# A change to a kernel

A Trainium2 kernel in raw Bass. Each change is traced through the code before it is run; then its result is given, and at the end why.

## The inputs

From the reference program:

~~~python
kernel_name = 'mk_prb_d1_jaxref_r8_047af4'
~~~

The reference program's inputs, by name, type and shape:

~~~text
L0_attn_x: float32 [2, 1024, 128]
L0_attn_qkv_w: float32 [384, 128]
L0_attn_qkv_b: float32 [384]
L0_attn_out_w: float32 [128, 128]
L0_attn_out_b: float32 [128]
L0_ffn_ew: float32 [6, 3]
L0_ffn_act_w: float32 [6]
L0_ffn_We: float32 [20, 128, 128]
L0_ffn_be: float32 [20, 128]
L0_ffn_Wq: float32 [6, 128, 128]
L0_ffn_Wk: float32 [6, 128, 128]
L0_ffn_Wv: float32 [6, 128, 128]
L0_ffn_Wo: float32 [6, 128, 128]
L0_ffn_ln_g: float32 [128]
L0_ffn_ln_b: float32 [128]
~~~

## The kernel

This version passes the check below. Parts that the changes do not touch are left out, as marked.

~~~python
import concourse.bass as bass
from concourse import mybir
from contextlib import ExitStack
F32 = mybir.dt.float32
BF16 = mybir.dt.bfloat16
ACT = mybir.ActivationFunctionType
ALU = mybir.AluOpType
AX = mybir.AxisListType
D = 128
NB, S = 2, 1024
T = NB * S
TT = T // 128
TB = S // 128
CH = 512
NCH = S // CH
HA, DA = 16, 8
HB, DB = 8, 16
NODES, PREV = 6, 5
UP = 8
RING = 4
STAGES = 4
KROW = 96
MROW = KROW
KALL = KROW + 3
STRIP = 32
GQ = 256
VW = 32
LROW = 16
SCALE_A, SCALE_B = DA ** -0.5, DB ** -0.5
# ... lines 30 to 33 left out
def edges():
    first, out = 0, []
    for c in range(NODES):
# ... lines 37 to 40 left out
KEY_TILES = {"A": [[0], [1, 7], [2, 6], [3, 5], [4]], "B": [[j] for j in range(TB)]}
N_TILES = {kind: len(KEY_TILES[kind]) for kind in "AB"}
N_PROBS = {"A": 5, "B": 4}
MT_SLOT = {"A": 1, "B": 3}
def key_tiles(kind, i):
    out, at = [], 0
    for j in KEY_TILES[kind][i]:
        q0 = 128 * j if kind == "A" else 0
        out.append((j, at, q0))
        at += S - q0
    return out
def query_tiles(kind, i):
    if kind == "B":
        return [(i, 0, S)]
    return [(TB - 1 - j, at, at + S - q0) for j, at, q0 in key_tiles(kind, i)]
def width(kind, i):
    return query_tiles(kind, i)[-1][2]
def pieces(kind, i):
    return [(lo, min(lo + CH, width(kind, i))) for lo in range(0, width(kind, i), CH)]
# ... lines 60 to 72 stand in the diff
            (4, 4): ("va", 2), (5, 2): ("va", 3)}
KINDS = ["A0", "AL", "AZ", "B0", "BL", "BE", "T"]
TIMES = {"A0": 1, "AL": NB * HA // UP - 2, "AZ": 1, "B0": 1, "BL": (NODES - 1) * NB, "BE": 1, "T": 1}
EXTRA = {"A0": START_AT, "AL": {}, "AZ": PREP_A_AT, "B0": PREP_AT, "BL": {**NODE_AT, **PREP_AT},
# ... lines 77 to 86 stand in the diff
    if which is None:
        return None
    turns = [0, 2, 3, 5, 6] if which == "A" and kind[0] != "A" else list(range(N_TILES[which]))
    return turns.index(turn) if turn in turns else None
def which_turns(kind):
    return "A" if kind[0] == "A" else "B"
def kind_at(kind, k, lag):
    if k - lag >= 0:
        return None if kind == "T" else kind[0]
    return {"A0": None, "AL": "A", "AZ": "A", "B0": "A", "BL": "B", "BE": "B", "T": "B"}[kind]
class Count:
    def __init__(self, **per):
        self.per = {k: per.get(k, 0) for k in KINDS}
    def before(self, kind, r):
        n = sum(self.per[x] * TIMES[x] for x in KINDS[:KINDS.index(kind)])
        return n + r * self.per[kind] if TIMES[kind] > 1 and self.per[kind] else n
    def after(self, kind, r):
        return self.before(kind, r) + self.per[kind]
# ... lines 105 to 108 left out
PHASES = Count(A0=1, AL=1, AZ=1, B0=1, BL=1, BE=1)
# ... lines 110 to 112 left out
PREPS = Count(AZ=1, B0=1, BL=1)
PREP_STEPS = Count(**{k: len(EXTRA[k]) for k in ("AZ", "B0", "BL")})
NODE_PHASES = Count(BL=1)
NORMS = Count(B0=NB, BL=1, BE=1, T=1)
CUR_COPIES = Count(BL=4)
# ... lines 118 to 120 left out
def added(kind, r, k):
    if k < -3:
        return ADDED.before(kind, r) - (N_TILES[kind_at(kind, 0, 3)] if kind_at(kind, 0, 3) else 0)
    return ADDED.before(kind, r) + steps_before(kind, k + 3, 2)
def piece_no(kind, k, j):
    which = kind_at(kind, k, 2)
    return pieces_before(kind, k) + sum(len(pieces(which, t)) for t in range(j))
def prep_no(kind, what, w):
    return [v for _, v in sorted(EXTRA[kind].items())].index((what, w)) + 1
def dual_attention_kernel(nc, x, w_qk, w_va, w_oa, b_a, out_b, cos, sin, ew, act_w, we_t, we_q,
                          be, wq, wk, wv, wo, ln_g, ln_b, out):
    ctx = ExitStack()
    with ctx:
# ... lines 134 to 139 left out
        qk_dram = {"A": nc.dram_tensor("dram_qk_a", (2, 6, NB * HA * DA, S), BF16).ap(),
                   "B": nc.dram_tensor("dram_qk_b", (2, 6, NB * HB * DB, S), BF16).ap()}
        raw_dram = {"A": nc.dram_tensor("dram_raw_a", (NB * HA, 128, GQ), F32).ap(),
                    "B": nc.dram_tensor("dram_raw_b", (NB * HB, 128, GQ), F32).ap()}
        rec_dram = {"A": nc.dram_tensor("dram_rec_a", (NB, HA, S), F32).ap(),
                    "B": nc.dram_tensor("dram_rec_b", (NB, HB, S), F32).ap()}
        srcT = sb("srcT", [128, NODES * T])
# ... lines 147 to 150 left out
        probs = [sb(f"probs{s}", [128, S]) for s in range(N_PROBS["B"])]
        vtok_a = sb("vtok_a", [128, TT * D])
        vtok_b = sb("vtok_b", [128, NB * TB * D])
        comp = sb("comp", [128, NODES * 5 * D])
        cur = sb("cur", [128, 4 * D])
# ... lines 156 to 159 left out
        ctx_a = sb("ctx_a", [128, T])
        table = sb("table", [128, 2 * S])
        ctx_b = sb("ctx_b", [128, S])
        rec_b = sb("rec_b", [128, S])
        vsrc = sb("vsrc", [128, S])
        full = [sb(f"full{s}", [128, CH]) for s in range(STAGES)]
        parts = [sb(f"parts{s}", [128, 3, CH], BF16) for s in range(STAGES)]
# ... lines 167 to 171 left out
        rope = [sb(f"rope{s}", [128, CH]) for s in range(2)]
# ... lines 173 to 176 left out
        ones_row = sb("ones_row", [1, 128])
        ewb = sb("ewb", [128, NODES * 3])
        actb = sb("actb", [128, NODES])
        be_sb = sb("be_sb", [128, NODES * 3])
        vbias = sb("vbias", [128, NODES * 3])
        row_o = sb("row_o", [1, 128])
        row_n = sb("row_n", [1, 128])
# ... lines 184 to 189 left out
        zeros = sb("zeros", [128, CH])
        fin = sb("fin", [128, T])
        raw_w = srcT[:, 2 * T:5 * T]
        we_t_sb = raw_w[:, 0:NODES * 3 * D]
        we_q_sb = raw_w[:, NODES * 3 * D:NODES * 4 * D]
        w4_sb = raw_w[:, NODES * 4 * D:NODES * 8 * D]
        xn = fin
        exps = {"B": probs, "A": probs + [rec_b]}
        s1 = [pb(f"s1_{n}", [128, S]) for n in range(2)]
        s2 = [pb(f"s2_{n}", [128, CH]) for n in range(2)]
        cps = pb("cps", [128, CH])
        misc = pb("misc", [128, CH])
        sems = ("wqk_in wa_in wb_in dve_const pool_const ln_stats ln_pow xn_ready xt_ps xt_sb dve_order rot_ps rot_done "
                "rope_full rope_hi rope_res rope_mid a_low va_ps va_sb comp_ps comp_sb wo_ready bias_ps bias_used x_ready "
                "cur_ready s1_ready max_done max_parts "
                "mt_ready mrow_sb s2_ready exp_done pv_done ctx_sb vs_ready prep_ps prep_full parts_done v_ready "
                "node_ready vsrc_in sums_in ctx_in rec_ready rec_out rec_in ctx_ready last_ctx xa_ps xa_done fin_ps fin_sb "
                "fin_stats fin_pow out_ready stored")
        (wqk_in, wa_in, wb_in, dve_const, pool_const, ln_stats, ln_pow, xn_ready, xt_ps, xt_sb, dve_order, rot_ps, rot_done,
         rope_full, rope_hi, rope_res, rope_mid, a_low, va_ps, va_sb, comp_ps, comp_sb, wo_ready, bias_ps,
         bias_used, x_ready, cur_ready, s1_ready, max_done,
         max_parts, mt_ready, mrow_sb, s2_ready, exp_done, pv_done, ctx_sb, vs_ready, prep_ps, prep_full,
         parts_done, v_ready, node_ready, vsrc_in, sums_in, ctx_in, rec_ready, rec_out, rec_in, ctx_ready, last_ctx, xa_ps,
         xa_done, fin_ps, fin_sb, fin_stats, fin_pow, out_ready, stored) = [sem(n) for n in sems.split()]
        x_in = [sem(f"x_in{n}") for n in range(NB)]
        qk_in = [sem(f"qk_in{n}") for n in range(RING)]
        ctx_out = [sem(f"ctx_out{n}") for n in range(2)]
        written = sem("written")
        a_written = [sem(f"a_written{n}") for n in range(STAGES)]
        half = [s1[n // 2][:, n % 2 * CH:(n % 2 + 1) * CH] for n in range(4)]
        misc_rows = misc[MROW:KALL, :].bitcast(BF16)
        def need(eng, s, value):
# ... lines 222 to 235 stand in the diff
        def head_row(kind, r, k, b):
            if kind[0] == "A" or kind == "B0" and k < 0:
                return {"A0": 0, "AL": r * UP + UP, "AZ": 3 * UP, "B0": 4 * UP}[kind] + k
            here = {"B0": 0, "BL": b * -1 + 1, "BE": 1, "T": 0}[kind]
            other = {"B0": 1, "BL": b, "BE": 0, "T": 1}[kind]
            return here * HB + k if 0 <= k < UP else other * HB + k % UP
        block = ctx.enter_context(nc.Block())
        @block.sync
        def _(sp):
# ... lines 245 to 261 left out
            sp.dma_start(we_q_sb.rearrange("p (n d) -> p n d", n=NODES),
                         we_q.rearrange("n p d -> p n d")).then_inc(wb_in, 16)
            for n, w in enumerate((wq, wk, wv, wo)):
                sp.dma_start(w4_sb[:, n * NODES * D:(n + 1) * NODES * D].rearrange("p (n d) -> p n d", n=NODES),
# ... lines 266 to 268 left out
            def write_parts(which, n, rows, op, w, done, parts_ready, only=(0, 1, 2)):
                for part in only:
                    lo, hi, step = (Q_ROWS, K_ROWS)[op][part]
                    groups = len(range(lo, hi, step))
                    sp.wait_ge(*parts_ready[part])
                    sp.dma_start(qk_dram[which][op, lo:hi:step, rows, w * CH:(w + 1) * CH
                                                ].rearrange("r p s -> p r s"),
                                 parts[n % STAGES][:, part:part + 1, :].broadcast_to([128, groups, CH])
                                 ).then_inc(done, 16)
            def write_a(n, only=(0, 1, 2)):
                b, w, op = n // (2 * NCH), n // 2 % NCH, n % 2
                write_parts("A", n, slice(b * 128, (b + 1) * 128), op, w, a_written[n % STAGES],
# ... lines 281 to 289 left out
            def load_unit(kind, r, k, b):
                which = "B" if kind[0] == "B" or (kind, k) == ("AZ", UP) else "A"
                row = 0 if (kind, k) == ("AZ", UP) else head_row(kind, r, k, b)
                dims, slot = (DA, DB)[which == "B"], k % RING
                if k < UP:
                    need(sp, pv_done, added(kind, r, k - RING))
                else:
                    need(sp, written, 4 * 3 * 16 * PREPS.after(kind, r))
                for op, dst in ((0, qs[slot]), (1, ks[slot])):
                    sp.dma_start(dst[0:6 * dims, :],
                                 qk_dram[which][op, :, bass.ds(row * dims, dims), :]
# ... lines 301 to 304 left out
            def store(n):
                t0, tiles = FINISH[n]
                sp.wait_ge(out_ready, n + 1)
                sp.dma_start(out.rearrange("(t p) d -> p t d", p=128)[:, t0:t0 + tiles, :],
                             fin[:, t0 * D:(t0 + tiles) * D].rearrange("p (t d) -> p t d", d=D)).then_inc(stored, 16)
            def norm_batches(kind, b):
                return {"B0": [0, 1], "BL": [b], "BE": [0], "T": [1]}.get(kind, [])
            def read_before(kind, r, b, which_of, what):
                which, heads, width = ("A", HA, DA) if kind == "B0" else ("B", HB, DB)
                cols = heads * S // 128
                for n in which_of:
                    batch = norm_batches(kind, b)[n]
                    raw = raw_dram[which][bass.ds(batch * heads, heads), :, :]
                    if what == "sums":
                        sp.dma_start(sums[:, n * cols:(n + 1) * cols],
                                     raw[:, LROW:128:VW, :].rearrange("h g (a n) -> h g a n", n=cols)
                                     ).then_inc(sums_in, 16)
                        continue
                    dst = ctx_a[:, n * S:(n + 1) * S] if which == "A" else ctx_b
                    for g in range(S // GQ):
                        sp.dma_start(dst[:, g * GQ:(g + 1) * GQ], raw[:, g * VW:g * VW + width, :]
                                     ).then_inc(ctx_in, 16)
            def spread_reciprocals(kind, r, b):
                which, heads, width = ("A", HA, DA) if kind == "B0" else ("B", HB, DB)
                cols = heads * S // 128
                sp.wait_ge(rec_ready, NORMS.after(kind, r))
# ... lines 331 to 336 stand in the diff
                    src = rec_dram[which][bass.ds(batch, 1), :, :].rearrange("o h n -> (o h) n")
                    sp.dma_start(dst, src.unsqueeze(1).broadcast_to([heads, width, S])).then_inc(rec_in, 16)
            def phase(kind, r, c, b):
                ph = PHASES.before(kind, r)
                for k in range(STEPS[kind]):
                    u = UP * ph + k
                    if k < UP - 1 and kind != "T":
                        load_unit(kind, r, k + 1, b)
                    if kind_at(kind, k, 3):
                        sp.wait_ge(ctx_sb, u - 2)
                        sp.dma_start(raw_dram[kind_at(kind, k, 3)][bass.ds(head_row(kind, r, k - 3, b), 1), :, :
                                                                   ].rearrange("o p n -> (o p) n"),
                                     csb[(k - 3) % 2][:, :]).then_inc(ctx_out[(k - 3) % 2], 16)
                    if k in READ_AT.get(kind, {}):
                        for s in ctx_out if k == 2 else ():
                            sp.wait_ge(s, 16 * (UP // 2) * ph)
                        sp.wait_ge(prep_ps, PREP_STEPS.before(kind, r))
                        if kind == "T":
                            sp.wait_ge(fin_ps, 2)
# ... lines 356 to 361 stand in the diff
                        write_a(2 * NCH + k - 3)
                    if kind == "A0" and k == UP - 1:
                        for s in a_written:
                            sp.wait_ge(s, 2 * 3 * 16)
                    if kind in PREPARES and k == 5:
                        need(sp, node_ready, 2 * NODE_PHASES.after(kind, r))
                        need(sp, prep_ps, PREP_STEPS.before(kind, r))
                        sp.dma_start(vsrc[:, :], srcT[:, bass.ds((c + 1) // 2 * T + b * S, S)]
# ... lines 370 to 382 stand in the diff
            for s in ctx_out:
                sp.wait_ge(s, 16 * UP // 2 * (NB * HA // UP + NODES * NB))
            sp.wait_ge(written, 4 * 3 * 16 * NODES * NB)
            sp.wait_ge(rec_out, 16 * NORMS.after("T", 0))
        @block.gpsimd
        def _(pool):
            pl = nc.gpsimd
# ... lines 390 to 398 left out
            for n in range(NB):
# ... lines 400 to 406 left out
            pl.memset(ones_row[:, :], 1.0).then_inc(pool_const, 1)
# ... lines 408 to 434 left out
            def phase(kind, r, c, b):
                ph = PHASES.before(kind, r)
                for k in range(STEPS[kind]):
                    u = UP * ph + k
                    if kind_at(kind, k, 1):
                        v, nm, mp = u - 1, neg_max[(k - 1) % 2], mparts[(k - 1) % 2]
                        pool.wait_ge(max_done, MAXIMA.before(kind, r) + (steps_before(kind, k, 0) if k else 0))
# ... lines 442 to 450 left out
                    if kind != "T":
                        which = kind[0]
                        dims = (DA, DB)[which == "B"]
                        batch = {"A0": 0, "AL": r, "AZ": 1, "B0": 0, "BL": b * -1 + 1, "BE": 1}[kind]
                        head = {"AL": (r * -1 + 1) * UP, "AZ": UP}.get(kind, 0) + k
                        need(pool, pv_done, added(kind, r, k - RING))
                        if kind in ("A0", "AL") and k == 0:
                            pool.wait_ge(va_sb, TT // 4 if kind == "AL" else TB // 4)
                        if which == "B":
                            pool.wait_ge(v_ready, NCH * PREPS.before(kind, r))
                        src = (vtok_a, vtok_b)[which == "B"][:, :].rearrange("p (t d) -> p t d", d=D)
                        pl.tensor_copy(vs[k % RING][:, :, 0:dims],
                                       src[:, bass.ds(batch * TB, TB), bass.ds(head * dims, dims)]
# ... lines 464 to 473 left out
                    if kind == "A0" and k == UP - 1:
                        pool.wait_ge(comp_sb, 3 * NODES)
                        pool.wait_ge(bias_used, 2)
                        pl.tensor_copy(cur[:, 0:2 * D], comp[:, 0:2 * D]).then_inc(cur_ready, 1)
                        pl.tensor_copy(cur_bias[:, 0:2], bias_b[:, 0:2]).then_inc(cur_ready, 1)
                    if kind == "BL" and k == 0:
                        pool.wait_ge(mrow_sb, u - 1)
                        pl.tensor_tensor(cur[:, 0:2 * D], comp[:, bass.ds(c * 5 * D, 2 * D)], zeros[:, 0:2 * D],
                                         ALU.add).then_inc(cur_ready, 1)
                        pl.tensor_copy(cur[:, 2 * D:4 * D], comp[:, bass.ds(c * 5 * D - 2 * D, 2 * D)]
                                       ).then_inc(cur_ready, 1)
                        pl.tensor_copy(cur_bias[:, 0:2], bias_b[:, bass.ds(c * 3, 2)]).then_inc(cur_ready, 1)
                        pl.tensor_copy(cur_bias[:, 2:3], bias_b[:, bass.ds(c * 3 - 1, 1)]).then_inc(cur_ready, 1)
                    if kind == "T" and k == 0:
                        deviations(0)
                    if k == NORM_AT.get(kind):
                        pool.wait_ge(rec_in, 16 * NORMS.after(kind, r))
                        pool.wait_ge(ctx_in, 16 * (S // GQ) * NORMS.after(kind, r))
                        if kind == "B0":
                            for n in range(NB):
                                pl.tensor_tensor(ctx_a[:, n * S:(n + 1) * S], ctx_a[:, n * S:(n + 1) * S],
                                                 table[:, n * S:(n + 1) * S], ALU.mult).then_inc(ctx_ready, 1)
                        else:
                            pl.tensor_tensor(ctx_b[:, :], ctx_b[:, :], rec_b[:, :], ALU.mult).then_inc(ctx_ready, 1)
                    for n in CUT_AT[kind].get(k, []):
                        g = 4 * PREPS.before(kind, r) + n
                        f, p = full[n % STAGES], parts[n % STAGES]
                        pool.wait_ge(prep_full, g + 1)
                        pl.tensor_tensor(p[:, 0, :], f[:, :], zeros[:, :], ALU.add).then_inc(parts_done, 1)
                        pool.wait_ge(parts_done, 4 * g + 1)
                        pl.tensor_tensor(f[:, :], f[:, :], p[:, 0, :], ALU.subtract).then_inc(parts_done, 1)
                        pool.wait_ge(parts_done, 4 * g + 2)
# ... lines 506 to 512 stand in the diff
        def _(act):
            def transposed(g):
                act.wait_ge(xt_ps, g + 1)
                nc.scalar.copy(srcT[:, g * CH:(g + 1) * CH], half[g]).then_inc(xt_sb, 1)
            def high_part(n):
                act.wait_ge(rope_full, n + 1)
                need(act, a_written[n % STAGES], 3 * 16 * (n // STAGES))
# ... lines 520 to 523 left out
            def values_a(g):
                act.wait_ge(va_ps, g + 1)
                nc.scalar.copy(vtok_a[:, g * CH:(g + 1) * CH], half[2 + g]).then_inc(va_sb, 1)
            def products(n):
                for w in range(3):
                    act.wait_ge(comp_ps, n + 1)
                    nc.scalar.activation(comp[:, (5 * n + w) * D:(5 * n + w + 1) * D],
# ... lines 531 to 545 left out
            for n in range(2, NODES):
                products(n)
            def phase(kind, r, c, b):
                ph = PHASES.before(kind, r)
                for k in range(STEPS[kind]):
                    u = UP * ph + k
                    for i in range(TURNS[kind]):
# ... lines 553 to 555 left out
                        which = kind_at(kind, k, 2)
                        j = step_at(kind, which, i)
                        if j is not None:
                            x0 = PIECES.before(kind, r) + piece_no(kind, k, j)
                            scale = (SCALE_A, SCALE_B)[which == "B"]
                            buf = exps[which][j % N_PROBS[which]]
                            need(act, pv_done, added(kind, r, k - 3) + j - N_PROBS[which] + 1)
                            for n, (lo, hi) in enumerate(pieces(which, j)):
# ... lines 564 to 567 left out
                        if i == 0 and kind_at(kind, k, 3):
                            act.wait_ge(pv_done, added(kind, r, k - 3))
                            need(act, ctx_out[(k - 3) % 2], 16 * ((UP // 2) * ph + (k - 3) // 2))
# ... lines 571 to 576 left out
                        if done in EXTRA[kind]:
                            extra(kind, r, c, b, ph, *EXTRA[kind][done])
            def extra(kind, r, c, b, ph, what, w):
                preps = PREPS.before(kind, r)
                steps = PREP_STEPS.before(kind, r) + (prep_no(kind, what, w) if kind in PREPARES else 0)
                if what == "node":
                    act.wait_ge(prep_ps, steps)
                    act.wait_ge(cur_ready, CUR_FIRST + CUR_COPIES.after(kind, r))
# ... lines 585 to 591 stand in the diff
                    bias = cur_bias[:, (what == "k"):(what == "k") + 1]
                    nc.scalar.activation(full[n % STAGES][:, :], misc[:, :], ACT.Identity, bias=bias
                                         ).then_inc(prep_full, 1)
                elif what == "v":
                    act.wait_ge(prep_ps, steps)
                    need(act, vs_ready, UP * ph)
                    nc.scalar.copy(vtok_b[:, bass.ds(b * TB * D + w * CH, CH)], misc[:, :]).then_inc(v_ready, 1)
                elif what == "va":
                    act.wait_ge(va_ps, w + 1)
                    nc.scalar.copy(vtok_a[:, w * CH:(w + 1) * CH], misc[:, :]).then_inc(va_sb, 1)
# ... lines 602 to 608 stand in the diff
        @block.vector
        def _(dve):
            ve = nc.vector
            order = [0]
            def after(ins):
                order[0] += 1
                ins.then_inc(dve_order, 1)
                dve.wait_ge(dve_order, order[0])
            def moments(src, t0, tiles):
                for t in range(t0, t0 + tiles):
                    last = ve.bn_stats(stats[:, 6 * t:6 * t + 6], src[:, t * D:(t + 1) * D])
                after(last)
                for t in range(t0, t0 + tiles):
                    last = ve.bn_aggr(mv[:, 2 * t:2 * t + 2], stats[:, 6 * t:6 * t + 6])
                after(last)
# ... lines 624 to 626 left out
            for n in range(NB):
# ... lines 628 to 636 left out
            def turn(m, bank):
# ... lines 638 to 640 left out
                need(dve, rope_full, n)
                ve.scalar_tensor_tensor(rope[h][:, :], bank[:, :], bias_a[:, 2 * op + h:2 * op + h + 1],
                                        table[:, h * S + w * CH:h * S + (w + 1) * CH], ALU.add, ALU.mult
                                        ).then_inc(rot_done, 1)
                if h:
                    dve.wait_ge(rot_done, m + 1)
                    need(dve, a_low, n - STAGES + 1)
# ... lines 648 to 650 left out
            for n in range(2 * NCH):
                for h in range(2):
                    turn(2 * n + h, (s2[0], s2[1], cps, misc)[(2 * n + h) % 4])
# ... lines 654 to 658 left out
            for n in range(NODES):
                ve.tensor_scalar(comp[:, (5 * n + 3) * D:(5 * n + 4) * D], w4_sb[:, (3 * NODES + n) * D:(3 * NODES + n + 1) * D],
                                 actb[:, n:n + 1], None, ALU.mult)
                last = ve.tensor_scalar(comp[:, (5 * n + 4) * D:(5 * n + 5) * D], we_q_sb[:, n * D:(n + 1) * D],
                                        ewb[:, 3 * n:3 * n + 1], None, ALU.mult)
            last.then_inc(wo_ready, 1)
            def biases(w):
                dve.wait_ge(bias_ps, w + 1)
                if w == 0:
                    ve.tensor_tensor(vbias[:, :], misc[:, 0:3 * NODES], ewb[:, :], ALU.mult).then_inc(bias_used, 1)
                    dve.wait_ge(bias_used, 1)
                    after(ve.tensor_copy(bias_b[:, :], vbias[:, :]))
                    after(ve.tensor_tensor(bias_b[:, 2:3 * NODES:3], be_sb[:, 0:3 * NODES:3], ewb[:, 0:3 * NODES:3],
                                           ALU.mult))
                elif w == 1:
                    ve.tensor_tensor(bias_b[:, 2:3 * NODES:3], misc[:, 0:NODES], bias_b[:, 2:3 * NODES:3],
                                     ALU.add).then_inc(bias_used, 1)
                elif w == 2:
                    ve.tensor_tensor(row_o[:, :], misc[0:1, 0:128], row_o[:, :], ALU.add)
                    ve.tensor_copy(row_n[:, :], misc[0:1, 128:256]).then_inc(bias_used, 1)
                else:
                    ve.tensor_tensor(lnb[:, :], misc[:, 0:128], lnb[:, :], ALU.add).then_inc(bias_used, 1)
            biases(0)
            def last_moments(n):
                t0, tiles = FINISH[n]
                dve.wait_ge(fin_sb, (t0 + tiles) // 4)
                moments(fin, t0, tiles)
                ve.tensor_scalar_add(rstd[:, t0:t0 + tiles], mv[:, 2 * t0 + 1:2 * (t0 + tiles):2], EPS_B
                                     ).then_inc(fin_stats, 1)
            def finish(n):
                t0, tiles = FINISH[n]
                dve.wait_ge(fin_pow, n + 1)
                for t in range(t0, t0 + tiles):
                    last = ve.tensor_scalar(fin[:, t * D:(t + 1) * D], fin[:, t * D:(t + 1) * D], mv[:, 2 * t:2 * t + 1],
                                            rstd[:, t:t + 1], ALU.subtract, ALU.mult)
                after(last)
                cols = slice(t0 * D, (t0 + tiles) * D)
                f3 = fin[:, cols].rearrange("p (t d) -> p t d", d=D)
                after(ve.tensor_tensor(f3, f3, lng[:, :].unsqueeze(1).broadcast_to([128, tiles, D]), ALU.mult))
                ve.tensor_tensor(fin[:, cols], fin[:, cols], xtok[:, cols], ALU.add).then_inc(out_ready, 1)
            def phase(kind, r, c, b):
                ph = PHASES.before(kind, r)
# ... lines 701 to 703 left out
                for k in range(STEPS[kind]):
                    u = UP * ph + k
                    for i in range(TURNS[kind]):
                        if kind != "T":
                            if i == 0:
                                need(dve, max_parts, 4 * (u - 1))
                            n = steps_before(kind, k, 0) + i
                            dve.wait_ge(s1_ready, MAXIMA.before(kind, r) + n + 1)
                            for t, lo, hi in query_tiles(kind[0], i):
# ... lines 713 to 719 stand in the diff
                                ve.reciprocal(sums[:, n * cols:(n + 1) * cols], sums[:, n * cols:(n + 1) * cols]
                                              ).then_inc(rec_ready, 1)
                        what, g = EXTRA[kind].get((k, i), ("", 0))
                        if what == "bias":
                            biases(g)
                        if what == "rot":
                            turn(g, misc)
                        if what == "xa":
                            dve.wait_ge(x_ready, 1)
# ... lines 729 to 735 stand in the diff
                cols = slice(w * CH, (w + 1) * CH)
                ve.tensor_tensor(ctx_b[:, cols], ctx_b[:, cols], rec_b[:, cols], ALU.mult).then_inc(last_ctx, 1)
            for n in range(1, len(FINISH)):
                last_moments(n)
            for n in range(1, len(FINISH)):
                finish(n)
        @block.tensor
        def _(pe):
            te = nc.tensor
            def mm(dst, lhsT, rhs, start=True, stop=True):
                return te.matmul(dst, lhsT, rhs, start=start, stop=stop)
            def mm_strips(dst, lhsT, rhs, start=True, stop=True):
                for c0 in range(0, 128, STRIP):
                    last = te.matmul(dst[c0:c0 + STRIP, :], lhsT[:, c0:c0 + STRIP], rhs, start=start, stop=stop,
                                     tile_position=(0, c0))
                return last
            pe.wait_ge(pool_const, 4)
            def transposes(batch):
                for t in range(batch * TB, (batch + 1) * TB):
                    pe.wait_ge(xn_ready, t + 1)
                    last = te.transpose(half[t // 4][:, t % 4 * 128:(t % 4 + 1) * 128], xn[:, t * D:(t + 1) * D],
                                        ident[:, :])
                    if t % 4 == 3:
                        last.then_inc(xt_ps, 1)
            def rotate(m, bank):
                chunk, w = m // 4, m % 4
                mm(bank[:, :], w_a[:, w * D:(w + 1) * D], srcT[:, chunk * CH:(chunk + 1) * CH]).then_inc(rot_ps, 1)
            def values_a(g, bank):
                for t in range(4):
                    last = mm(bank[:, t * D:(t + 1) * D], srcT[:, (4 * g + t) * D:(4 * g + t + 1) * D],
                              w_a[:, 4 * D:5 * D])
                last.then_inc(va_ps, 1)
            def products(n):
                need(pe, va_sb, min(n - 1, 2))
                need(pe, comp_sb, 3 * (n - 3))
                for w in range(3):
                    last = mm(half[n % 4][:, w * D:(w + 1) * D], we_t_sb[:, (3 * n + w) * D:(3 * n + w + 1) * D],
                              w4_sb[:, (w * NODES + n) * D:(w * NODES + n + 1) * D])
                last.then_inc(comp_ps, 1)
            transposes(0)
            pe.wait_ge(wqk_in, 16)
            for m in range(4 * NCH):
                pe.wait_ge(xt_sb, m // 4 + 1)
                need(pe, rot_done, m - 3)
                rotate(m, (s2[0], s2[1], cps, misc)[m % 4])
# ... lines 781 to 791 left out
            def biases(w):
                if w == 0:
                    for n in range(NODES):
                        for x in range(3):
                            last = mm(misc[:, 3 * n + x:3 * n + x + 1],
                                      w4_sb[:, (x * NODES + n) * D:(x * NODES + n + 1) * D],
                                      be_sb[:, 3 * n + x:3 * n + x + 1])
                elif w == 1:
                    pe.wait_ge(bias_used, 1)
                    pe.wait_ge(wo_ready, 1)
                    for n in range(NODES):
                        last = mm(misc[:, n:n + 1], comp[:, (5 * n + 3) * D:(5 * n + 4) * D],
                                  vbias[:, 3 * n + 2:3 * n + 3])
                elif w == 2:
                    mm(misc[0:1, 0:128], bias_a[:, 4:5], w_a[:, 5 * D:6 * D])
                    last = mm(misc[0:1, 128:256], bias_b[:, 3 * NODES - 1:3 * NODES], ident[:, :])
                else:
                    last = mm(misc[:, 0:128], ones_row[:, :], row_o[:, :])
                last.then_inc(bias_ps, 1)
            pe.wait_ge(rot_done, 4 * NCH)
            biases(0)
            for n in range(2, NODES):
                products(n)
            pe.wait_ge(comp_sb, 3 * NODES)
            pe.wait_ge(pool_const, N_CONST)
            def context(which, u, i, k, exp_no):
                pe.wait_ge(exp_done, exp_no)
                if i == 0:
                    need(pe, ctx_sb, u)
                    pe.wait_ge(vs_ready, u + 1)
                for j, at, q0 in key_tiles(which, i):
                    for g in range(q0 // GQ, S // GQ):
                        lo, hi = max(g * GQ, q0), (g + 1) * GQ
                        last = te.matmul(cps[g * VW:(g + 1) * VW, lo - g * GQ:GQ], vs[k % RING][:, j, :],
                                         exps[which][i % N_PROBS[which]][:, at + lo - q0:at + hi - q0],
                                         start=(i == 0), stop=(j == last_tile(which, g)),
                                         tile_position=(0, g * VW))
                last.then_inc(pv_done, 1)
            def release(kind, r, what, w):
                preps = PREPS.before(kind, r)
                if what == "mt":
                    return mrow_sb, UP * PHASES.before(kind, r) + w
# ... lines 834 to 840 stand in the diff
                    return {"bias": bias_used, "rot": rot_done, "va": va_sb}[what], w + 1
                return (xa_done, w + 1) if what == "xa" else (fin_sb, w + 1)
            def bank_free(kind, r, k, i, extra):
                uses = [(u, MT_SLOT[which_turns(kind)], 0, "mt", u) for u in range(STEPS[kind]) if kind_at(kind, u, 1)]
                uses = sorted(uses + [(*at, 1, *v) for at, v in EXTRA[kind].items()])
                n = [x[:3] for x in uses].index((k, i, int(extra)))
                if n:
                    need(pe, *release(kind, r, *uses[n - 1][3:]))
                else:
                    need(pe, mrow_sb, UP * PHASES.before(kind, r) - 1)
            def extra(kind, r, c, b, what, w):
                cols = slice(w * CH, (w + 1) * CH)
# ... lines 853 to 872 stand in the diff
                    biases(w)
                elif what == "rot":
                    pe.wait_ge(xt_sb, w // 4 + 1)
                    rotate(w, misc)
                elif what == "va":
                    values_a(w, misc)
# ... lines 879 to 885 stand in the diff
                    pe.wait_ge(ctx_ready, NORMS.after(kind, r))
                    last_node(0, w, misc, ("skip", "context"))
            def last_node(batch, w, bank, terms):
                at = (5 * (NODES - 1)) * D
                for t in range(4 * w, 4 * w + 4):
# ... lines 891 to 901 stand in the diff
            def phase(kind, r, c, b):
                ph = PHASES.before(kind, r)
                for k in range(STEPS[kind]):
                    u = UP * ph + k
                    which = kind_at(kind, k, 2)
                    for i in range(TURNS[kind]):
                        j = step_at(kind, which, i)
                        if j is not None:
# ... lines 910 to 912 left out
                            for n, (lo, hi) in enumerate(pieces(which, j)):
                                x0 = piece_no(kind, k, j) + n
                                bank = s2[x0 % 2]
                                need(pe, exp_done, PIECES.before(kind, r) + x0 - 1)
                                for t, at, q0 in key_tiles(which, j):
                                    first, end = max(lo, at), min(hi, at + S - q0)
                                    if first >= end:
                                        continue
                                    diagonal = which == "A" and first == at
                                    last = mm_strips(bank[:, first - lo:end - lo], ky[0:KALL, t * 128:(t + 1) * 128],
                                              q[0:KALL, q0 + first - at:q0 + end - at], stop=not diagonal)
                                    if diagonal:
                                        last = mm_strips(bank[:, at - lo:at - lo + 128], ident_h[:, :], mask_k[:, :],
                                                  start=False)
                                last.then_inc(s2_ready, 1)
                        if kind != "T":
# ... lines 929 to 932 left out
                            need(pe, max_done, MAXIMA.before(kind, r) + n - 1)
                            for t, at, end in query_tiles(kind[0], i):
                                for lo, hi in pieces(kind[0], i):
                                    lo, hi = max(lo, at), min(hi, end)
                                    if lo >= hi:
                                        continue
                                    diagonal = kind[0] == "A" and hi == end
                                    last = mm_strips(s1[n % 2][:, lo:hi], q[0:KROW, t * 128:(t + 1) * 128],
                                              ky[0:KROW, lo - at:hi - at], stop=not diagonal)
                                    if diagonal:
                                        last = mm_strips(s1[n % 2][:, end - 128:end], ident_h[:, :], mask_q[:, :],
                                                  start=False)
                            last.then_inc(s1_ready, 1)
                        if i == 0 and kind_at(kind, k, 3):
                            context(kind_at(kind, k, 3), u - 3, N_TILES[kind_at(kind, k, 3)] - 1, k - 3,
                                    PIECES.before(kind, r) + pieces_before(kind, k))
                        elif j:
                            context(which, u - 2, j - 1, k - 2, PIECES.before(kind, r) + piece_no(kind, k, j))
                        if i == MT_SLOT[which_turns(kind)] and kind_at(kind, k, 1):
                            pe.wait_ge(max_parts, 4 * u)
                            bank_free(kind, r, k, i, False)
                            for t in range(TB):
                                last = te.transpose(misc_rows[:, t * 128:(t + 1) * 128],
                                                    mparts[(k - 1) % 2][:, t:3 * TB:TB], ident_h[:, :],
                                                    tile_position=(0, MROW))
                            last.then_inc(mt_ready, 1)
# ... lines 959 to 965 stand in the diff
            for w in range(NCH):
                pe.wait_ge(last_ctx, w + 1)
                last_node(1, w, (misc, s2[0])[w], ("context",))
def rotation_tables():
    import numpy as np
    half = DA // 2
    inv = (1.0 / np.float32(10000.0) ** (np.arange(half, dtype=np.float32) / np.float32(half))).astype(np.float32)
    angles = np.outer(np.arange(S, dtype=np.float32), inv).astype(np.float32)
    cos, sin = np.cos(angles).T, np.sin(angles).T
    cos = np.tile(np.concatenate([cos, cos]), (HA, 1))
    sin = np.tile(np.concatenate([-sin, sin]), (HA, 1))
    return np.ascontiguousarray(cos, dtype=np.float32), np.ascontiguousarray(sin, dtype=np.float32)
def kernel(**inputs):
# ... lines 979 to 982 left out
    swap = np.arange(D).reshape(HA, 2, DA // 2)[:, ::-1].reshape(-1)
# ... lines 984 to 986 left out
    order = np.array([e for node, _ in edges() for e in node])
# ... lines 988 to 1009 left out
    return r.results[0]["out"].reshape(NB, S, D)
~~~

## The check

Each version is built for the chip and then run in the instruction-level simulator with its race detector on. The run must end, and the outputs must be finite and agree with the reference within bounds. A version can fail by a data race, a semaphore race, a deadlock, NaN or inf, wrong values, a read of memory that it has not written, or a refusal by the build. The simulator fills memory that was never written with NaN and refuses most reads of bytes that still belong to an earlier tile.

## Change 1, to the kernel above

~~~diff
--- before.py
+++ after.py
@@ -60,13 +60,13 @@
 def last_tile(kind, g):
     return [j for tiles in KEY_TILES[kind] for j in tiles if kind == "B" or 128 * j < GQ * (g + 1)][-1]
 N_PIECES = {k: sum(len(pieces(k, j)) for j in range(N_TILES[k])) for k in "AB"}
-NODE_AT = {(4, 1): ("node", 0), (4, 5): ("node", 1)}
-PREP_AT = {(4, 7): ("q", 0), (5, 1): ("q", 1), (5, 5): ("k", 0), (5, 7): ("k", 1),
+NODE_AT = {(4, 4): ("node", 0), (4, 6): ("node", 1)}
+PREP_AT = {(1, 1): ("k", 0), (1, 5): ("k", 1), (5, 1): ("q", 0), (5, 5): ("q", 1),
            (6, 1): ("v", 0), (6, 5): ("v", 1)}
-PREP_A_AT = {(2, 2): ("q", 0), (3, 2): ("q", 1), (4, 2): ("k", 0), (5, 2): ("k", 1),
+PREP_A_AT = {(2, 2): ("k", 0), (3, 2): ("k", 1), (4, 2): ("q", 0), (5, 2): ("q", 1),
              (6, 2): ("v", 0), (6, 4): ("v", 1)}
 XA_AT = {(1, 1): ("xa", 0), (1, 5): ("xa", 1), (2, 1): ("xa", 2), (2, 5): ("xa", 3)}
-FIN_AT = {(4, 1): ("fin", 0), (4, 5): ("fin", 1)}
+FIN_AT = {(4, 4): ("fin", 0), (4, 6): ("fin", 1)}
 START_AT = {(0, 0): ("bias", 1), (0, 1): ("bias", 2), (0, 2): ("bias", 3),
             (0, 4): ("rot", 8), (1, 2): ("rot", 9), (1, 4): ("rot", 10), (2, 2): ("rot", 11),
             (2, 4): ("rot", 12), (3, 2): ("rot", 13), (3, 4): ("rot", 14), (4, 2): ("rot", 15),
@@ -77,10 +77,10 @@
          "BE": {**XA_AT, **FIN_AT}, "T": {}}
 PREPARES = ("AZ", "B0", "BL")
 CUT_AT = {**{k: {} for k in ("A0", "AL", "BE", "T")}, "AZ": {3: [0], 4: [1], 5: [2], 6: [3]},
-          "B0": {5: [0, 1], 6: [2, 3]}, "BL": {5: [0, 1], 6: [2, 3]}}
+          "B0": {1: [0], 2: [1], 5: [2], 6: [3]}, "BL": {1: [0], 2: [1], 5: [2], 6: [3]}}
 READ_AT = {"B0": {2: [0], 3: [1]}, "BL": {2: [0]}, "BE": {2: [0]}, "T": {2: [0]}}
 SPREAD_AT = {"B0": 4, "BL": 3, "BE": 3, "T": 2}
-NORM_AT = {"B0": 7, "BL": 3, "BE": 3}
+NORM_AT = {"B0": 7, "BL": 4, "BE": 4}
 STEPS = {k: 3 if k == "T" else UP for k in KINDS}
 TURNS = {k: N_TILES["A"] if k[0] == "A" else TB for k in KINDS}
 def step_at(kind, which, turn):
@@ -222,14 +222,14 @@
             if isinstance(value, int) and value <= 0:
                 return
             eng.wait_ge(s, value)
-        def walk(eng, phase):
+        def walk(phase):
             phase("A0", 0, 0, 0)
-            with eng.Fori(0, TIMES["AL"]) as r:
+            for r in range(TIMES["AL"]):
                 phase("AL", r, 0, 0)
             phase("AZ", 0, 0, 0)
             phase("B0", 0, 0, 1)
-            with eng.Fori(1, NODES) as c:
-                with eng.Fori(0, NB) as b:
+            for c in range(1, NODES):
+                for b in range(NB):
                     phase("BL", (c - 1) * NB + b, c, b)
             phase("BE", 0, 0, 0)
             phase("T", 0, 0, 1)
@@ -331,6 +331,8 @@
                 for n, batch in enumerate(norm_batches(kind, b)):
                     sp.dma_start(rec_dram[which][bass.ds(batch, 1), :, :].rearrange("o h (a n) -> (o h a) n", n=cols),
                                  sums[:, n * cols:(n + 1) * cols]).then_inc(rec_out, 16)
+            def read_reciprocals(kind, r, b):
+                which, heads, width = ("A", HA, DA) if kind == "B0" else ("B", HB, DB)
                 sp.wait_ge(rec_out, 16 * NORMS.after(kind, r))
                 for n, batch in enumerate(norm_batches(kind, b)):
                     dst = table[:, n * S:(n + 1) * S] if which == "A" else rec_b[:, :]
@@ -356,6 +358,8 @@
                         read_before(kind, r, b, READ_AT[kind][k], "sums")
                     if k == SPREAD_AT.get(kind):
                         spread_reciprocals(kind, r, b)
+                    if k == SPREAD_AT.get(kind):
+                        read_reciprocals(kind, r, b)
                     if k in READ_AT.get(kind, {}):
                         read_before(kind, r, b, READ_AT[kind][k], "contexts")
                     if kind == "A0" and 3 <= k < 3 + 2 * NCH:
@@ -370,13 +374,13 @@
                                      ).then_inc(vsrc_in, 16)
                     for n in CUT_AT[kind].get(k, []):
                         g = 4 * PREPS.before(kind, r) + n
-                        write_parts("B", n, bass.ds(b * 128, 128), n // 2, n % 2, written,
+                        write_parts("B", n, bass.ds(b * 128, 128), 1 - n // 2, n % 2, written,
                                     [(parts_done, 4 * g + 1), (parts_done, 4 * g + 3), (parts_done, 4 * g + 4)])
                     if k == UP - 1 and kind not in ("BE", "T"):
                         load_unit(kind, r, UP, b)
                     if kind == "T" and k == 1:
                         store(0)
-            walk(sp, phase)
+            walk(phase)
             for n in range(1, len(FINISH)):
                 store(n)
             sp.wait_ge(stored, 16 * len(FINISH))
@@ -506,7 +510,7 @@
                         pl.tensor_tensor(p[:, 1, :], f[:, :], zeros[:, :], ALU.add).then_inc(parts_done, 1)
                         pool.wait_ge(parts_done, 4 * g + 3)
                         pl.tensor_tensor(p[:, 2, :], f[:, :], p[:, 1, :], ALU.subtract).then_inc(parts_done, 1)
-            walk(pool, phase)
+            walk(phase)
             for n in range(1, len(FINISH)):
                 deviations(n)
         @block.scalar
@@ -585,7 +589,7 @@
                     nc.scalar.activation(srcT[:, bass.ds(c * T + b * S + w * CH, CH)], misc[:, :], ACT.Identity,
                                          bias=cur_bias[:, 2:3]).then_inc(node_ready, 1)
                 elif what in ("q", "k"):
-                    n = 2 * (what == "k") + w
+                    n = 2 * (what == "q") + w
                     act.wait_ge(prep_ps, steps)
                     act.wait_ge(cur_ready, CUR_FIRST + CUR_COPIES.after(kind, r))
                     need(act, written, 4 * 3 * 16 * preps)
@@ -602,7 +606,7 @@
                 elif what == "fin":
                     act.wait_ge(fin_ps, w + 1)
                     nc.scalar.copy(fin[:, w * CH:(w + 1) * CH], misc[:, :]).then_inc(fin_sb, 1)
-            walk(act, phase)
+            walk(phase)
             for w in range(NCH):
                 act.wait_ge(fin_ps, NCH + w + 1)
                 nc.scalar.copy(fin[:, S + w * CH:S + (w + 1) * CH], (misc, s2[0])[w][:, :]).then_inc(fin_sb, 1)
@@ -713,7 +717,7 @@
                                 last = ve.tensor_reduce(neg_max[k % 2][:, t:t + 1], s1[n % 2][:, lo:hi], AX.X,
                                                         ALU.max, negate=True)
                             last.then_inc(max_done, 1)
-                        if NORMS.per[kind] and (k, i) == ((2, 7) if kind == "T" else (SPREAD_AT[kind], 1)):
+                        if NORMS.per[kind] and (k, i) == ((2, 7) if kind == "T" else (SPREAD_AT[kind], 0)):
                             dve.wait_ge(sums_in, 16 * NORMS.after(kind, r))
                             cols = (HA if kind == "B0" else HB) * S // 128
                             for n in range(NORMS.per[kind]):
@@ -729,7 +733,7 @@
                             dve.wait_ge(xa_ps, g + 1)
                             ve.tensor_tensor(xtok[:, g * CH:(g + 1) * CH], misc[:, :], xtok[:, g * CH:(g + 1) * CH],
                                              ALU.add).then_inc(xa_done, 1)
-            walk(dve, phase)
+            walk(phase)
             for w in range(NCH):
                 dve.wait_ge(rec_in, 16 * NORMS.after("T", 0))
                 dve.wait_ge(ctx_in, 16 * (S // GQ) * NORMS.after("T", 0))
@@ -834,7 +838,7 @@
                 if what == "node":
                     return node_ready, 2 * NODE_PHASES.before(kind, r) + w + 1
                 if what in ("q", "k"):
-                    return prep_full, 4 * preps + 2 * (what == "k") + w + 1
+                    return prep_full, 4 * preps + 2 * (what == "q") + w + 1
                 if what == "v":
                     return v_ready, NCH * preps + w + 1
                 if what in ("bias", "rot", "va"):
@@ -853,20 +857,20 @@
                 if what == "node":
                     pe.wait_ge(ctx_ready, NORMS.after(kind, r))
                     pe.wait_ge(cur_ready, CUR_FIRST + CUR_COPIES.after(kind, r))
-                    mm(misc[:, :], cur[:, 2 * D:3 * D], ctx_b[:, cols], stop=False)
-                    mm(misc[:, :], cur[:, 3 * D:4 * D], srcT[:, bass.ds((c - 1) * T + b * S + w * CH, CH)],
-                       start=False).then_inc(prep_ps, 1)
+                    mm_strips(misc[:, :], cur[:, 2 * D:3 * D], ctx_b[:, cols], stop=False)
+                    mm_strips(misc[:, :], cur[:, 3 * D:4 * D], srcT[:, bass.ds((c - 1) * T + b * S + w * CH, CH)],
+                              start=False).then_inc(prep_ps, 1)
                 elif what in ("q", "k"):
                     op = int(what == "k")
                     need(pe, node_ready, 2 * NODE_PHASES.before(kind, r) + (1 if (what, w) == ("q", 0) else 2)
                          if NODE_PHASES.per[kind] else 0)
                     pe.wait_ge(cur_ready, CUR_FIRST + CUR_COPIES.after(kind, r))
                     at = (c // PREV if op else c) * T + b * S + w * CH
-                    mm(misc[:, :], cur[:, op * D:(op + 1) * D], srcT[:, bass.ds(at, CH)]).then_inc(prep_ps, 1)
+                    mm_strips(misc[:, :], cur[:, op * D:(op + 1) * D], srcT[:, bass.ds(at, CH)]).then_inc(prep_ps, 1)
                 elif what == "v":
                     pe.wait_ge(vsrc_in, 16 * PREPS.after(kind, r))
                     for t in range(4):
-                        last = mm(misc[:, t * D:(t + 1) * D], vsrc[:, w * CH + t * 128:w * CH + (t + 1) * 128],
+                        last = mm_strips(misc[:, t * D:(t + 1) * D], vsrc[:, w * CH + t * 128:w * CH + (t + 1) * 128],
                                   comp[:, bass.ds(c * 5 * D + 2 * D, D)])
                     last.then_inc(prep_ps, 1)
                 elif what == "bias":
@@ -879,7 +883,7 @@
                 elif what == "xa":
                     pe.wait_ge(ctx_ready, NB)
                     for t in range(4):
-                        last = mm(misc[:, t * D:(t + 1) * D], ctx_a[:, (4 * w + t) * 128:(4 * w + t + 1) * 128],
+                        last = mm_strips(misc[:, t * D:(t + 1) * D], ctx_a[:, (4 * w + t) * 128:(4 * w + t + 1) * 128],
                                   w_a[:, 5 * D:6 * D])
                     last.then_inc(xa_ps, 1)
                 else:
@@ -891,11 +895,11 @@
                     dst, tok = bank[:, t % 4 * D:(t % 4 + 1) * D], slice(t * 128, (t + 1) * 128)
                     src = (NODES - 1) * T + batch * S + t * 128
                     if "skip" in terms:
-                        mm(dst, srcT[:, src:src + 128], comp[:, at + 4 * D:at + 5 * D],
+                        mm_strips(dst, srcT[:, src:src + 128], comp[:, at + 4 * D:at + 5 * D],
                            start="context" in terms or t % 4 == 0, stop=False)
-                        mm(dst, ones_row[:, :], row_n[:, :], start=False, stop=False)
+                        mm_strips(dst, ones_row[:, :], row_n[:, :], start=False, stop=False)
                     if "context" in terms:
-                        last = mm(dst, ctx_b[:, tok], comp[:, at + 3 * D:at + 4 * D], start=False,
+                        last = mm_strips(dst, ctx_b[:, tok], comp[:, at + 3 * D:at + 4 * D], start=False,
                                   stop="skip" in terms or t % 4 == 3)
                 if "context" in terms:
                     last.then_inc(fin_ps, 1)
@@ -959,7 +963,7 @@
                         if (k, i) in EXTRA[kind]:
                             bank_free(kind, r, k, i, True)
                             extra(kind, r, c, b, *EXTRA[kind][k, i])
-            walk(pe, phase)
+            walk(phase)
             pe.wait_ge(fin_sb, NCH)
             for w in range(NCH):
                 last_node(1, w, (misc, s2[0])[w], ("skip",))
~~~

### Trace

1. Hunks in order.
- Schedules: NODE_AT moves to (4,4),(4,6). PREP_AT puts k at (1,1),(1,5) and q at (5,1),(5,5). PREP_A_AT swaps k and q. FIN_AT moves to (4,4),(4,6). All use the `misc` bank.
- CUT_AT for B0 and BL becomes {1:[0],2:[1],5:[2],6:[3]} (`full`, `parts`, `parts_done`). NORM_AT for BL and BE goes from 3 to 4.
- `walk` becomes Python loops in place of `Fori`, and its callers lose the engine argument.
- `spread_reciprocals` is split. `read_reciprocals` holds the `rec_out` wait and the `rec_in` DMAs.
- `write_parts` takes op `1 - n // 2`.
- ACT and the PE release use `2 * (what == "q")` for the piece number.
- The DVE reciprocal moves from slot 1 to slot 0.
- PE uses `mm_strips` instead of `mm` for node, q, k, v, xa and the last node.

2. Unrolling. `walk` now passes integers for r, c and b. `bass.ds(batch, 1)` and `need` accept integers, and `need` returns early on values of zero or less. `Count.before` gives plain integers: for BL, `n + r * self.per[kind]`. The order of phases is unchanged: A0, AL twice (2*16//8 - 2 = 2), AZ, B0, BL ten times, BE, T. The old calls `walk(sp, phase)` and the rest are all edited, so no stale argument remains.

3. Numbering of pieces. ACT sets `n = 2 * (what == "q") + w`, so k0 is 0, k1 is 1, q0 is 2 and q1 is 3. SP writes op `1 - n // 2`: n=0,1 gives op 1 (k), n=2,3 gives op 0 (q). The load uses `((0, qs[slot]), (1, ks[slot]))`, so the meanings agree. The release value `4 * preps + 2 * (what == "q") + w + 1` is 1 for k0 and 4 for q1, matching the `prep_full` order. `prep_no` sorts EXTRA by place, so BL numbers k0=1, k1=2, node0=3, node1=4, q0=5, q1=6, v0=7, v1=8, which is also the PE order.

4. AZ and B0. In AZ, Pool cuts pieces at 3,4,5,6 after their ACT writes from places (2,2),(3,2),(4,2),(5,2). In B0, piece 0 is produced at (1,1) and cut at step 1, and piece 1 comes from (1,5) and is cut at step 2. Does PE block in either phase on `node_ready`? The expression is `2 * NODE_PHASES.before(kind, r) + (...) if NODE_PHASES.per[kind] else 0`. The conditional covers the whole sum, and `NODE_PHASES = Count(BL=1)` gives per = 0 for AZ and B0, so the value is 0 and no wait is issued. `full` and `parts` are guarded by `need(act, written, 4 * 3 * 16 * preps)`: 192 in B0, the total of AZ's writes.

5. Strips. `mm_strips` writes `dst[c0:c0 + STRIP, :]` with `lhsT[:, c0:c0 + STRIP]` at tile position (0, c0). For node, dst is 128x512 fp32, one bank. By the Trainium skill, `first_mm` clears bits only in the quadrants that a matmul writes, so the start of one strip leaves the other three strips alone. The second group of four node strips adds with `start=False`. The returned `last` carries the increment, and matmuls complete in program order on TensorE, so the earlier strips are covered. `ones_row[:, :]` is [1,128], and its column slices are legal strips.

6. Norm chain. SP issues the sums at step 2 (B0 also at 3) before the spread at step 4 (BL: 3). DVE at (SPREAD_AT, 0) waits `sums_in`, 16 * NORMS.after, which those DMAs provide; SP then waits `rec_ready`. Pool's NORM_AT, 4 for BL, waits `rec_in` issued by SP at step 3. No cycle appears here within one phase.

7. BL, first trip (kind BL, r=0, c=1, b=0). PE walks k and i in program order: `if (k, i) in EXTRA[kind]`, then `bank_free`, then `extra`. The first extra is now ("k", 0) at (1,1). What does it wait for? `need(pe, node_ready, 2 * NODE_PHASES.before(kind, r) + (1 if (what, w) == ("q", 0) else 2) if NODE_PHASES.per[kind] else 0)`. Here NODE_PHASES.before("BL", 0) = 0, per = 1, and (what, w) is ("k", 0), not ("q", 0). The value is 0 + 2 = 2, so PE waits for `node_ready >= 2`.

8. Who raises `node_ready`? The printed increment is in ACT's "node" branch, `bias=cur_bias[:, 2:3]).then_inc(node_ready, 1)`, and B0 has no node entry. Every count in the code (`2 * NODE_PHASES.before(kind, r) + w + 1` in the release, `2 * NODE_PHASES.after(kind, r)` in SP) assumes two per BL phase, so the value on entry to BL r=0 is 0. ACT's node branch opens with `act.wait_ge(prep_ps, steps)`, with steps = PREP_STEPS.before + 3 for node0. PE supplies that increment from `mm_strips(misc[:, :], cur[:, 3 * D:4 * D], ...)` at (4,4), behind the blocked wait in PE's own stream.

9. Could the data need justify or relax the wait? The k operand is `c // PREV`: 0 for c=1..4 and 1 for c=5, so the data come from an earlier node and the wait is not needed for data. It is still issued as written. Before the change, k stood at (5,5), after both nodes at (4,1) and (4,5), so a value of 2 was reachable. No hunk alters this `need`; it stands as context in the q/k branch.

10. Could another place let PE through? PE is one stream, and neither (1,5) nor (4,4) can be reached before (1,1) passes. The other engines then starve: Pool's cut 0 of BL waits `prep_full`, and SP's write waits `parts_done`. At r=9 the demand would be 20 with 18 on hand, the same shortfall of two.

11. Remaining places. FIN_AT in BE follows the NORM_AT 4 multiply through `ctx_ready`. q at (5,1) waits for 1 after node0, which is consistent. ACT's left-out turn lines do not affect the wait in step 7.

12. Weighing. No fault closes the run before BL in the printed lines. In the first BL phase PE waits for node results that its own later matmuls must feed, on every schedule. The forecast is a deadlock at BL step 1, turn 1, found when the simulator stops.

Verdict before the run: it deadlocks (chance of passing: 3 in 100).

### Result

The version deadlocked.

~~~text
DeadlockException: Deadlock detected!
simulate(): machine quiescent with 17 timeline(s) still parked — deadlock:
  core 0 I-1868: parked on SemWait { wait: SyncWait { sync_type: semaphore, id: 138, ant_name: Some("prep_full"), wait_mode: sem_ge_imm, wait_value: Some(9), wait_reg: None }, receive_overhead_ns: 35 }
  core 0 I-20044: parked on SemWait { wait: SyncWait { sync_type: semaphore, id: 141, ant_name: Some("node_ready"), wait_mode: sem_ge_imm, wait_value: Some(2), wait_reg: None }, receive_overhead_ns: 12 }
  core 0 I-402: parked on SemWait { wait: SyncWait { sync_type: semaphore, id: 139, ant_name: Some("parts_done"), wait_mode: sem_ge_imm, wait_value: Some(33), wait_reg: None }, receive_overhead_ns: 0 }
  core 0 I-4661: parked on SemWait { wait: SyncWait { sync_type: semaphore, id: 132, ant_name: Some("s2_ready"), wait_mode: sem_ge_imm, wait_value: Some(405), wait_reg: None }, receive_overhead_ns: 8 }
  core 0 I-9716: parked on SemWait { wait: SyncWait { sync_type: semaphore, id: 127, ant_name: Some("s1_ready"), wait_mode: sem_ge_imm, wait_value: Some(235), wait_reg: None }, receive_overhead_ns: 7 }
[cut]
~~~

## Trying a fix

Step 7 already found this fault. The `node_ready` wait for 2 is PE's at ("k", 0); Pool's `prep_full` 9 and SP's `parts_done` 33 follow from `g` = 8. The list is cut. Pieces of k need only earlier phases' nodes; q needs its own `w + 1`.

~~~diff
--- before.py
+++ after.py
@@ -863,5 +863,5 @@
                 elif what in ("q", "k"):
                     op = int(what == "k")
-                    need(pe, node_ready, 2 * NODE_PHASES.before(kind, r) + (1 if (what, w) == ("q", 0) else 2)
+                    need(pe, node_ready, 2 * NODE_PHASES.before(kind, r) + (w + 1 if what == "q" else 0)
                          if NODE_PHASES.per[kind] else 0)
                     pe.wait_ge(cur_ready, CUR_FIRST + CUR_COPIES.after(kind, r))
~~~

For k the wait becomes 2 * r, met by the preceding BL phases; at c=5 it still covers node 1, written at c=1. q0 and q1 keep waits for one and two nodes of their own phase. The earlier K writes to `qk_dram` follow PE's first use of the previous loads of that batch, and the norm chain reaches (4, 4) without a cycle. Left-out ACT turn lines could hide a second fault in phases never reached, but a pass is likely. Chance of passing: 86 in 100.

The patched version passed the check.

The pass confirms that PE's `node_ready` wait at ("k", 0) was the only fault the check met: all ten BL phases, BE and T now end with agreeing values, though no chip ran the patched version. The patch cures the fault. The wait kept for k adds no order, because PE's q1 wait of the preceding BL phase already asked for 2 * r. Nothing of the change is given up. The hunks were tested together, so none is proven alone.

## Why change 1 failed

The rule comes from the code: an engine runs its stream in order, and a wait whose increment depends on a later instruction of that same stream is never met. In the kernel before the change the same line was safe, because k stood at (5, 5) and (5, 7), after both nodes at (4, 1) and (4, 5). A chip would hang too (not run), since no increment can arrive.

The trace in hindsight. Steps 7 and 8 decided it and hold. Recounted: the `prep_no` order 1 to 8, 192 for `written` in B0, 2 AL trips, 10 BL trips, and 20 against 18 at r=9 all hold. Step 9 found that k does not need the wait for data; the patched version lowers it to what earlier phases have already raised. It keeps the strips, the unrolled loops and the split reciprocal reads, which settles steps 2, 5 and 6 for the check only. Step 10's starving of Pool and SP fits the parked waits. Neither deciding step rested on left-out lines.

To carry over. When a schedule change moves a step earlier or later in an engine's stream, recompute each wait of that step and of the steps it passes, including unedited ones, and check that no increment they need comes, directly or through another engine, from work later in that same stream.
